# First-group bias path, prep-tile loads and TensorE ordering in a two-layer per-category / per-expert kernel written with explicit semaphores

A Trainium2 kernel in raw Bass, reviewed for correctness before it was run.

## The reference

~~~python
import numpy as np
import jax
import jax.numpy as jnp
def _softmax(x, axis=-1):
    return jax.nn.softmax(x, axis=axis)
def _gelu(x):
    return jax.nn.gelu(x, approximate=True)
def _silu(x):
    return jax.nn.silu(x)
def _sigmoid(x):
    return jax.nn.sigmoid(x)
def _layernorm(x, axis=-1, eps=1e-05):
    m = jnp.mean(x, axis=axis, keepdims=True)
    v = jnp.var(x, axis=axis, keepdims=True)
    return (x - m) / jnp.sqrt(v + eps)
def _scatter_add(tgt, idx, src, axis=0):
    return tgt.at[idx].add(src)
def _segment_sum(src, seg, n):
    return jax.ops.segment_sum(src, seg, n)
kernel_name = 'mk_cond_resid_d2_seqx_r2_81a4c7'
def setup_inputs(seed: int=0):
    np.random.seed(seed)
    _w = jnp.asarray
    def _rec_inputs():
        import jax
        import jax.numpy as jnp
        _rk = jax.random.key(seed)
        x = -0.0003929 + 0.9999 * jax.random.normal(jax.random.fold_in(_rk, 1), (64, 128, 512), jnp.float32)
        _lenS = 128 - jax.random.randint(jax.random.fold_in(_rk, 7), (64,), 0, max(1, 128 // 4) + 1, jnp.int32)
        _lenS2 = 128 - jax.random.randint(jax.random.fold_in(_rk, 8), (64,), 0, max(1, 128 // 4) + 1, jnp.int32)
        itok_B_0_63 = jax.random.randint(jax.random.fold_in(_rk, 11), (64,), 0, 64, jnp.int32)
        itok_B_0_15 = jax.random.randint(jax.random.fold_in(_rk, 12), (64,), 0, 16, jnp.int32)
        return (x, itok_B_0_63, itok_B_0_15)
    x, itok_B_0_63, itok_B_0_15 = _rec_inputs()
    def _L0_cond_setup():
        import jax, jax.numpy as jnp
        import numpy as np
        NUM_CATEGORIES = 64
        INPUT_DIM = 512
        HIDDEN_DIM = 512
        B = 128
        S = 64
        key = jax.random.key(seed)
        kx, kc, kw = jax.random.split(key, 3)
        x = jax.random.normal(kx, (B, S, INPUT_DIM), dtype=jnp.float32)
        cat_ids = jax.random.randint(kc, (B,), 0, NUM_CATEGORIES, dtype=jnp.int32)
        W = 0.02 * jax.random.normal(kw, (NUM_CATEGORIES, INPUT_DIM, HIDDEN_DIM), dtype=jnp.float32)
        b = jnp.zeros((NUM_CATEGORIES, HIDDEN_DIM), dtype=jnp.float32)
        return {'x': x, 'cat_ids': cat_ids, 'W': W, 'b': b}
    _L0_cond_all = _L0_cond_setup()
    _L0_cond_in = {k: v for k, v in _L0_cond_all.items() if k in ('W', 'b')}
    del _L0_cond_all
    def _L1_cond_setup():
        import jax, jax.numpy as jnp
        import numpy as np
        B, N, DIM = (32, 512, 512)
        HID = 2048
        PART = 128
        OUT = 512
        SHARED = OUT - PART
        E = 16
        key = jax.random.key(seed)
        ks = jax.random.split(key, 8)
        s = 0.02
        return {'x': jax.random.normal(ks[0], (B, N, DIM), dtype=jnp.float32), 'indices': jax.random.randint(ks[1], (B,), 0, E, dtype=jnp.int64), 'fc1_w': jax.random.normal(ks[2], (HID, DIM), dtype=jnp.float32) * s, 'fc1_b': jnp.zeros((HID,), dtype=jnp.float32), 'fc2_w': jax.random.normal(ks[3], (SHARED, HID), dtype=jnp.float32) * s, 'fc2_b': jnp.zeros((SHARED,), dtype=jnp.float32), 'experts_w': jax.random.normal(ks[4], (E, PART, HID), dtype=jnp.float32) * s, 'experts_b': jnp.zeros((E, PART), dtype=jnp.float32)}
    _L1_cond_all = _L1_cond_setup()
    _L1_cond_in = {k: v for k, v in _L1_cond_all.items() if k in ('fc1_w', 'fc1_b', 'fc2_w', 'fc2_b', 'experts_w', 'experts_b')}
    del _L1_cond_all
    return {'x': x, 'itok_B_0_63': itok_B_0_63, 'itok_B_0_15': itok_B_0_15, 'L0_cond_W': _L0_cond_in['W'], 'L0_cond_b': _L0_cond_in['b'], 'L1_cond_fc1_w': _L1_cond_in['fc1_w'], 'L1_cond_fc1_b': _L1_cond_in['fc1_b'], 'L1_cond_fc2_w': _L1_cond_in['fc2_w'], 'L1_cond_fc2_b': _L1_cond_in['fc2_b'], 'L1_cond_experts_w': _L1_cond_in['experts_w'], 'L1_cond_experts_b': _L1_cond_in['experts_b']}
def reference(x, itok_B_0_63, itok_B_0_15, L0_cond_W, L0_cond_b, L1_cond_fc1_w, L1_cond_fc1_b, L1_cond_fc2_w, L1_cond_fc2_b, L1_cond_experts_w, L1_cond_experts_b):
    import jax
    import jax.numpy as jnp
    def _L0_cond_ref(x, cat_ids, W, b):
        import jax, jax.numpy as jnp
        import numpy as np
        NUM_CATEGORIES = 64
        INPUT_DIM = 512
        HIDDEN_DIM = 512
        B = 128
        S = 64
        selected_W = W[cat_ids]
        selected_b = b[cat_ids]
        out = jnp.einsum('bsd,bdh->bsh', x, selected_W) + selected_b[:, None, :]
        return out
    def _L1_cond_ref(x, indices, fc1_w, fc1_b, fc2_w, fc2_b, experts_w, experts_b):
        import jax, jax.numpy as jnp
        import numpy as np
        B, N, DIM = (32, 512, 512)
        HID = 2048
        PART = 128
        OUT = 512
        SHARED = OUT - PART
        E = 16
        h = jax.nn.gelu(jnp.einsum('bnd,hd->bnh', x, fc1_w) + fc1_b, approximate=False)
        shared = jnp.einsum('bnh,sh->bns', h, fc2_w) + fc2_b
        We = experts_w[indices]
        be = experts_b[indices]
        expert_x = jnp.einsum('bnh,bph->bnp', h, We) + be[:, None, :]
        return jnp.concatenate([shared, expert_x], axis=-1)
    x = x + _L0_cond_ref(x, itok_B_0_63, L0_cond_W, L0_cond_b)
    x = x + _L1_cond_ref(x, itok_B_0_15, L1_cond_fc1_w, L1_cond_fc1_b, L1_cond_fc2_w, L1_cond_fc2_b, L1_cond_experts_w, L1_cond_experts_b)
    return x
_drawn_inputs = setup_inputs
def setup_inputs(seed=0):
    import zlib
    import numpy as np
    out = dict(_drawn_inputs(seed))
    spreads = {'L0_cond_b': (0.0, 0.1),
     'L1_cond_fc1_b': (0.0, 0.1),
     'L1_cond_fc2_b': (0.0, 0.1),
     'L1_cond_experts_b': (0.0, 0.1)}
    factors = {}
    for name, (base, spread) in spreads.items():
        noise = np.random.default_rng([zlib.crc32(name.encode()), seed]).standard_normal(out[name].shape)
        drawn = base * np.exp(spread * noise) if base else spread * noise
        out[name] = jnp.asarray(drawn.astype(out[name].dtype))
    for name, factor in factors.items():
        out[name] = (out[name] * factor).astype(out[name].dtype)
    return out
~~~

## The kernel before

This version deadlocked:

~~~text
DeadlockException: Deadlock detected!
simulate(): machine quiescent with 17 timeline(s) still parked — deadlock:
  core 0 I-2117: parked on SemWait { wait: SyncWait { sync_type: semaphore, id: 111, ant_name: Some("x_in"), wait_mode: sem_ge_imm, wait_value: Some(16), wait_reg: None }, receive_overhead_ns: 8 }
  core 0 I-2336: parked on SemWait { wait: SyncWait { sync_type: semaphore, id: 107, ant_name: Some("w_in1"), wait_mode: sem_ge_imm, wait_value: Some(80), wait_reg: None }, receive_overhead_ns: 4 }
  core 0 I-3010: parked on SemWait { wait: SyncWait { sync_type: semaphore, id: 135, ant_name: Some("w_hi"), wait_mode: sem_ge_imm, wait_value: Some(18), wait_reg: None }, receive_overhead_ns: 7 }
  core 0 I-3011: parked on DeviceAcquire { device: Engine { engine: DVE, component: WAIT_STAGE }, role: OTHER, parts: DeviceParts { mask: 65535, mode: 0 } }
  core 0 I-3013: parked on DeviceAcquire { device: Engine { engine: DVE, component: WAIT_STAGE }, role: OTHER, parts: DeviceParts { mask: 65535, mode: 0 } }
  core 0 I-3015: parked on DeviceAcquire { device: Engine { engine: DVE, component: WAIT_STAGE }, role: OTHER, parts: DeviceParts { mask: 65535, mode: 0 } }
  core 0 I-3017: parked on DeviceAcquire { device: Engine { engine: DVE, component: WAIT_STAGE }, role: OTHER, parts: DeviceParts { mask: 65535, mode: 0 } }
  core 0 I-3019: parked on DeviceAcquire { device: Engine { engine: DVE, component: WAIT_STAGE }, role: OTHER, parts: DeviceParts { mask: 65535, mode: 0 } }
[cut]
~~~

~~~python
import concourse.bass as bass
from concourse import mybir
from contextlib import ExitStack
F32 = mybir.dt.float32
F32R = mybir.dt.float32r
I32 = mybir.dt.int32
ALU = mybir.AluOpType
ACT = mybir.ActivationFunctionType
P = 128
DGE_SCRATCH = 1024
def build(nc, x, cat_ids, exp_ids, l0_w, l0_b, fc1_w, fc1_b, fc2_w, fc2_b, exp_w, exp_b, out):
    B, S, D = x.shape
    HID = fc1_w.shape[0]
    SHARED = fc2_w.shape[0]
    PART = exp_w.shape[1]
    assert S == P and PART == P and D == 4 * P and SHARED + PART == D
    GB = 4
    NG = B // GB
    KD = D // P
    NC = HID // P
    assert NC == GB * KD
    NS = SHARED // P
    NQ = HID // D
    QUAD = 4
    WSLOTS = 4
    PSLOTS = 3
    Q = 32
    NPREP = NC + NS * NQ
    ctx = ExitStack()
    with ctx:
        def sb(name, shape, dt=F32):
            return ctx.enter_context(nc.sbuf_tensor(name, shape, dt))
        def pb(name):
            return ctx.enter_context(nc.psum_tensor(name, [P, 512], F32))
        def sem(name):
            return ctx.enter_context(nc.semaphore(name))
        w1 = sb("w1", [P, 2, KD, HID], F32R)
        W2_SIZE = 2 * NC * SHARED
        RING_SIZE = 2 * 2 * (GB // 2) * (3 * P)
        w2e = sb("w2e", [P, W2_SIZE + RING_SIZE], F32R)
        w2 = w2e[:, 0:W2_SIZE].rearrange("p (w c n) -> p w c n", w=2, c=NC)
        ring = w2e[:, W2_SIZE:].rearrange("p (s w q v n) -> p s w q v n", s=2, w=2, q=GB // 2, v=3)
        b1 = sb("b1", [P, NC])
        b2_all = sb("b2_all", [P, SHARED])
        ident = sb("ident", [P, P])
        cats = sb("cats", [1, B], I32)
        exps = sb("exps", [1, B], I32)
        w_raw = sb("w_raw", [P, WSLOTS, D])
        w_split = sb("w_split", [P, 2, 2, D], F32R)
        x_raw = sb("x_raw", [P, D])
        x_blocks = sb("x_blocks", [P, D])
        x_whole_t = sb("x_whole_t", [P, D])
        x_t = sb("x_t", [P, 2, KD, S], F32R)
        b0_all = sb("b0_all", [P, D])
        y = sb("y", [P, GB, D])
        y_t = sb("y_t", [P, 2, KD, GB, S], F32R)
        prep_raw = sb("prep_raw", [P, 2, D])
        g_raw = sb("g_raw", [P, 2, GB * S])
        h = sb("h", [P, 2, 2, GB * S], F32R)
        e_blocks = sb("e_blocks", [P, 2, GB, QUAD * P])
        e_whole = sb("e_whole", [P, GB * P])
        b1_rows = e_blocks[0:NC, 1, 0, 0:P]
        be_all = sb("be_all", [P, GB, PART])
        resid = sb("resid", [P, GB, D])
        ps_out = [pb(f"ps_out{b}") for b in range(GB)]
        ps_h = pb("ps_h")
        ps_y = pb("ps_y")
        ps_e = pb("ps_e")
        ps_t = pb("ps_t")
        consts_in = sem("consts_in")
        cats_in = sem("cats_in")
        exps_in = sem("exps_in")
        prep_in = [sem(f"prep_in{i}") for i in range(PSLOTS)]
        w_in = [sem(f"w_in{i}") for i in range(WSLOTS)]
        x_blocks_in = sem("x_blocks_in")
        x_in = sem("x_in")
        first_x_in = [sem(f"first_x_in{b}") for b in range(GB)]
        b0_in = sem("b0_in")
        be_in = sem("be_in")
        e_in = [sem(f"e_in{i}") for i in range(2)]
        out_stored = sem("out_stored")
        ident_zeroed = sem("ident_zeroed")
        ident_ready = sem("ident_ready")
        xb_ready = sem("xb_ready")
        resid_ready = sem("resid_ready")
        b1_turned = sem("b1_turned")
        prep_turned = sem("prep_turned")
        x_turned = sem("x_turned")
        y_turned = sem("y_turned")
        e_turned = sem("e_turned")
        l0_done = sem("l0_done")
        fc1_done = sem("fc1_done")
        fc2_done = sem("fc2_done")
        b1_ready = sem("b1_ready")
        prep_hi = sem("prep_hi")
        w_hi = sem("w_hi")
        x_hi = sem("x_hi")
        y_hi = sem("y_hi")
        e_hi = sem("e_hi")
        gelu_done = sem("gelu_done")
        prep_lo = sem("prep_lo")
        w_lo = sem("w_lo")
        x_lo = sem("x_lo")
        y_lo = sem("y_lo")
        e_lo = sem("e_lo")
        h_hi = sem("h_hi")
        h_lo = sem("h_lo")
        last_ready = sem("last_ready")
        y_ready = sem("y_ready")
        out_ready = sem("out_ready")
        def after(eng, s, value):
            if not (isinstance(value, int) and value <= 0):
                eng.wait_ge(s, value)
        def first(G):
            return isinstance(G, int) and G == 0
        def fc2_tiles(q):
            return [("fc2", NS - 1, q)] + [("fc2", n, q) for n in range(NS - 1)]
        PREP = ([("fc1", m) for m in range(2)] + fc2_tiles(0) + [("fc1", m) for m in range(2, 6)] + fc2_tiles(1)
                + [("fc1", m) for m in range(6, 10)] + fc2_tiles(2) + [("fc1", m) for m in range(10, 14)]
                + fc2_tiles(3) + [("fc1", m) for m in range(14, NC)])
        PREP_FIRST = 5
        PREP_RATE = 2
        assert len(PREP) == NPREP and NPREP - PREP_FIRST <= PREP_RATE * NC
        def prep_beside(j):
            return range(PSLOTS) if j == 0 else [t for t in range(PSLOTS, PREP_FIRST) if j == 2 + KD * (t - PSLOTS + 1)]
        def prep_in_step(g, c, n):
            t = PREP_FIRST + PREP_RATE * c + n
            return t if first(g) and t < NPREP else None
        def prep_count(*tile):
            return PREP.index(tile) + 1
        def prep_bank(t):
            return ps_out[t % GB] if t < PREP_FIRST else ps_t
        def prep_slot(t):
            return t % PSLOTS if t < PREP_FIRST else t % 2
        def prep_tile(t):
            return g_raw[:, 1, :] if prep_slot(t) == 2 else prep_raw[:, prep_slot(t), :]
        def prep_earlier(t):
            return [u for u in range(t) if prep_slot(u) == prep_slot(t)]
        def prep_later(u):
            return [t for t in range(PSLOTS, NPREP) if max(prep_earlier(t)) == u]
        def prep_dst(t, half):
            if PREP[t][0] == "fc1":
                m = PREP[t][1]
                return w1[:, half, :, m * P:(m + 1) * P]
            _, n, q = PREP[t]
            return w2[:, half, 4 * q:4 * q + 4, n * P:(n + 1) * P]
        def hidden_rows(c):
            return (c % QUAD) * (NC // QUAD) + c // QUAD
        def prep_src(t):
            if PREP[t][0] == "fc1":
                m = hidden_rows(PREP[t][1])
                return fc1_w[m * P:(m + 1) * P, :]
            _, n, q = PREP[t]
            return fc2_w[n * P:(n + 1) * P, :].rearrange("p (k u h) -> u p k h", k=QUAD, h=P)[q]
        def experts_of(slot, half):
            return ring[:, slot, half, :, 0:3:2, :]
        def fc2_columns(c, slot, half, b):
            shared = (half * NC + c) * SHARED
            second = W2_SIZE + ((slot * 2 + half) * (GB // 2) + b // 2) * 3 * P + (b % 2) * P
            return bass.AP(w2e, shared, [[W2_SIZE + RING_SIZE, P], [second - shared, 2], [1, 2 * P]])
        def experts_arrived(g, quad):
            return 16 * GB * (P // Q) * (g * (NC // QUAD // 2) + quad // 2 + 1)
        def h_bank(c):
            return ps_h if c % 2 else ps_e
        def x_whole(G):
            return four(ps_t if first(G) else x_whole_t)
        def x_halves(G, b):
            return h[:, 1, :, :].rearrange("p w (k s) -> p w k s", k=KD) if first(G) and b % 2 else x_t
        def l0_bank(G, b):
            return ps_h if first(G) and b % 2 else ps_y
        def y_bank(G, b):
            if first(G):
                return ps_y if b == GB - 1 else ps_e
            return ps_e if b % 2 else ps_t
        def four(bank):
            return bank[:, :].rearrange("p (k n) -> p k n", k=4)
        def groups(eng, body):
            body(0, True)
            with eng.Fori(1, NG - 1) as g:
                body(g, True)
            body(NG - 1, False)
        block = ctx.enter_context(nc.Block())
        def load_prep(eng, t):
            if t is None:
                return
            after(eng, prep_turned, max(prep_earlier(t), default=-1) + 1)
            dst = prep_tile(t) if PREP[t][0] == "fc1" else prep_tile(t).rearrange("p (k h) -> p k h", k=QUAD)
            eng.dma_start(dst, prep_src(t)).then_inc(prep_in[prep_slot(t)], 16)
        @block.sync
        def _(sp):
            def index(table, position, count):
                return sp.value_load(table[0:1, bass.ds(position, 1)], min_val=0, max_val=count - 1)
            def load_x(G, b):
                after(sp, y_ready, G * GB + b)
                sp.dma_start(x_raw[:, :], x[bass.ds(G * GB + b, 1), :, :].rearrange("o s d -> (o s) d"))\
                  .then_inc(x_in, 16)
            def load_first_x(b):
                sp.dma_start(resid[:, b, :], x[b, :, :]).then_inc(first_x_in[b], 16)
            def load_x_blocks(G, b):
                after(sp, x_turned, G * GB + b)
                for i in range(P // Q):
                    src = x[bass.ds(G * GB + b, 1), :, :].rearrange("o (j q) (k i r) -> i q k (o j) r", q=Q, k=KD, r=Q)[i]
                    sp.dma_start(x_blocks[i * Q:(i + 1) * Q, :].rearrange("q (k j r) -> q k j r", k=KD, r=Q), src)\
                      .then_inc(x_blocks_in, 16)
            def load_l0(G, b, k):
                if k == 0:
                    load_l0.cat = index(cats, G * GB + b, l0_w.shape[0])
                    if not first(G):
                        load_x_blocks(G, b)
                after(sp, w_lo, G * NC + b * KD + k - WSLOTS + 1)
                sp.dma_start(w_raw[:, k, :], l0_w[bass.ds(load_l0.cat, 1), k * P:(k + 1) * P, :]
                             .rearrange("o d n -> (o d) n")).then_inc(w_in[k], 16)
                if k == 0:
                    after(sp, xb_ready, G * GB + b)
                    sp.dma_start(b0_all[:, :], l0_b[bass.ds(load_l0.cat, 1), :].to_broadcast([P, D]))\
                      .then_inc(b0_in, 16)
                if k == 2 and not first(G):
                    load_x(G, b)
            def load_experts(g, quad, idx, batches):
                after(sp, e_turned, g * NC + QUAD * (quad - 1))
                if first(g) and quad == 1:
                    sp.wait_ge(b1_turned, 1)
                for b in batches:
                    for i in range(P // Q):
                        src = exp_w[bass.ds(idx[b], 1), :, :]\
                            .rearrange("o (j q) (c u i r) -> u i q c (o j) r", q=Q, c=QUAD, i=P // Q, r=Q)[quad, i]
                        sp.dma_start(e_blocks[i * Q:(i + 1) * Q, quad % 2, b, :]
                                     .rearrange("q (c j r) -> q c j r", c=QUAD, r=Q), src).then_inc(e_in[quad % 2], 16)
            def load_expert_bias(g, idx):
                after(sp, resid_ready, g * GB)
                for b in range(GB):
                    sp.dma_start(be_all[:, b, :], exp_b[bass.ds(idx[b], 1), :].to_broadcast([P, PART]))\
                      .then_inc(be_in, 16)
            def store(g):
                for b in range(GB):
                    after(sp, out_ready, g * GB + b + 1)
                    sp.dma_start(out[bass.ds(g * GB + b, 1), :, :].rearrange("o s d -> (o s) d"), resid[:, b, :])\
                      .then_inc(out_stored, 16)
            sp.dma_start(cats[:, :], cat_ids.rearrange("(o n) -> o n", o=1)).then_inc(cats_in, 16)
            load_first_x(0)
            sp.wait_ge(cats_in, 16)
            first_experts = []
            for j in range(NC):
                load_l0(0, j // KD, j % KD)
                for t in prep_beside(j):
                    for u in prep_later(t):
                        load_prep(sp, u)
                if j % KD == KD - 2 and j // KD + 1 < GB:
                    load_first_x(j // KD + 1)
                if j == KD:
                    sp.wait_ge(exps_in, 16)
                if KD <= j < KD + GB:
                    first_experts.append(index(exps, j - KD, exp_w.shape[0]))
                if j == 1:
                    sp.dma_start(exps[:, :], exp_ids.rearrange("(o n) -> o n", o=1)).then_inc(exps_in, 16)
                    sp.dma_start(b1_rows, fc1_b.rearrange("(c p) -> c p", p=P)).then_inc(consts_in, 16)
                    sp.dma_start(b2_all[:, :], fc2_b.rearrange("(o n) -> o n", o=1).to_broadcast([P, SHARED]))\
                      .then_inc(consts_in, 16)
            load_l0(1, 0, 0)
            load_experts(0, 0, first_experts, range(GB))
            load_expert_bias(0, first_experts)
            def body(g, more):
                idx = first_experts if first(g) else [index(exps, g * GB + b, exp_w.shape[0]) for b in range(GB)]
                for c in range(NC):
                    if c % QUAD in (1, 2):
                        batches = range(2) if c % QUAD == 1 else range(2, GB)
                        if c + QUAD < NC:
                            load_experts(g, c // QUAD + 1, idx, batches)
                        elif more:
                            if c % QUAD == 1:
                                next_idx = [index(exps, (g + 1) * GB + b, exp_w.shape[0]) for b in range(GB)]
                            load_experts(g + 1, 0, next_idx, batches)
                    if more and c == NC - 1:
                        load_expert_bias(g + 1, next_idx)
                    for n in range(PREP_RATE):
                        for u in prep_later(prep_in_step(g, c, n)):
                            load_prep(sp, u)
                    if c == WSLOTS and not first(g):
                        store(g - 1)
                    if more and not (first(g) and c == 0):
                        load_l0(g + 1, c // KD, c % KD)
                if not more:
                    store(g)
            groups(sp, body)
            sp.wait_ge(out_stored, 16 * B)
        @block.gpsimd
        def _(pool):
            nc.gpsimd.memset(ident[:, :], 0.0).then_inc(ident_zeroed, 1)
            pool.wait_ge(ident_zeroed, 1)
            nc.gpsimd.affine_select(out=ident[:, :], in_=ident[:, :], compare_op=ALU.not_equal, fill=1.0,
                                    base=0, pattern=[[-1, P]], channel_multiplier=1).then_inc(ident_ready, 1)
            def add_b0(G, b):
                if first(G):
                    pool.wait_ge(first_x_in[b], 16)
                    after(pool, y_ready, b)
                    source = resid[:, b, :]
                else:
                    after(pool, x_in, 16 * ((G - 1) * GB + b + 1))
                    source = x_raw[:, :]
                after(pool, b0_in, 16 * (G * GB + b + 1))
                nc.gpsimd.tensor_tensor(x_raw[:, :], source, b0_all[:, :], ALU.add).then_inc(xb_ready, 1)
            def add_out_bias(G, b):
                after(pool, y_turned, G * GB + b + 1)
                after(pool, out_stored, G * GB * 16)
                if first(G) and b == 0:
                    pool.wait_ge(x_turned, GB)
                if b == 0:
                    after(pool, be_in, (G + 1) * GB * 16)
                nc.gpsimd.tensor_tensor(resid[:, b, 0:SHARED], y[:, b, 0:SHARED], b2_all[:, :], ALU.add)
                nc.gpsimd.tensor_tensor(resid[:, b, SHARED:D], y[:, b, SHARED:D], be_all[:, b, :], ALU.add)\
                    .then_inc(resid_ready, 1)
            for b in range(GB):
                add_b0(0, b)
            pool.wait_ge(consts_in, 16 * 2)
            def body(g, more):
                for step, b in (("x", 0), ("y", 0), ("x", 1), ("y", 1), ("y", 2), ("y", 3), ("x", 2), ("x", 3)):
                    if step == "y":
                        add_out_bias(g, b)
                    elif more:
                        add_b0(g + 1, b)
            groups(pool, body)
        @block.scalar
        def _(act):
            def w_high(G, j):
                after(act, w_in[j % WSLOTS], 16 * (G * (NC // WSLOTS) + j // WSLOTS + 1))
                after(act, l0_done, G * NC + j - 1)
                nc.scalar.copy(w_split[:, j % 2, 0, :], w_raw[:, j % WSLOTS, :]).then_inc(w_hi, 1)
            def x_high(G, b):
                after(act, x_turned, G * GB + b + 1)
                after(act, l0_done, G * NC + (b - 1 if first(G) else b) * KD)
                nc.scalar.copy(x_halves(G, b)[:, 0, :, :], x_whole(G)).then_inc(x_hi, 1)
            def y_high(G, b):
                after(act, y_turned, G * GB + b + 1)
                nc.scalar.copy(y_t[:, 0, :, b, :], four(y_bank(G, b))).then_inc(y_hi, 1)
            def e_high(g, c):
                after(act, e_turned, g * NC + c + 1)
                after(act, fc2_done, (g * NC + c - 1) * GB)
                nc.scalar.copy(experts_of(c % 2, 0), e_whole[:, :].rearrange("p (q v n) -> p q v n", q=GB // 2, v=2))\
                    .then_inc(e_hi, 1)
            def prep_high(t):
                if t is None:
                    return
                act.wait_ge(prep_turned, t + 1)
                nc.scalar.copy(prep_dst(t, 0), four(prep_bank(t))).then_inc(prep_hi, 1)
            def gelu(g, c):
                after(act, fc1_done, g * NC + c + 1)
                after(act, h_lo, g * NC + c - 1)
                nc.scalar.activation(g_raw[:, c % 2, :], h_bank(c)[:, :], ACT.Gelu, bias=b1[:, hidden_rows(c):hidden_rows(c) + 1])\
                    .then_inc(gelu_done, 1)
            for t in range(PSLOTS):
                load_prep(act, t)
            act.wait_ge(ident_ready, 1)
            nc.scalar.activation(g_raw[:, 0, 0:1], ident[:, 0:1], ACT.Gelu)
            for j in range(NC):
                if j > 0 and j + 1 < NC:
                    w_high(0, j + 1)
                if j % KD == 1 and j > KD:
                    y_high(0, j // KD - 1)
                if j % KD == KD - 1 and j + 1 < NC:
                    x_high(0, j // KD + 1)
                for t in prep_beside(j):
                    if t == PSLOTS - 1:
                        x_high(0, 0)
                        w_high(0, 0)
                        w_high(0, 1)
                    prep_high(t)
                if j == 2:
                    act.wait_ge(b1_turned, 1)
                    nc.scalar.copy(b1[:, :], ps_e[:, 0:NC]).then_inc(b1_ready, 1)
            y_high(0, GB - 1)
            act.wait_ge(b1_ready, 1)
            def body(g, more):
                for c in range(NC):
                    if more:
                        w_high(g + 1, c)
                        if c % KD == 0:
                            x_high(g + 1, c // KD)
                    e_high(g, c)
                    gelu(g, c)
                    for n in range(PREP_RATE):
                        prep_high(prep_in_step(g, c, n))
                if more:
                    for b in range(GB):
                        y_high(g + 1, b)
            groups(act, body)
        @block.vector
        def _(dve):
            def minus(dst, whole, high):
                return nc.vector.tensor_tensor(dst, whole, high.bitcast(F32), ALU.subtract)
            def prep_low(t):
                if t is None:
                    return
                dve.wait_ge(prep_hi, t + 1)
                minus(prep_dst(t, 1), four(prep_bank(t)), prep_dst(t, 0)).then_inc(prep_lo, 1)
            def w_low(G, j):
                after(dve, w_hi, G * NC + j + 1)
                minus(w_split[:, j % 2, 1, :], w_raw[:, j % WSLOTS, :], w_split[:, j % 2, 0, :]).then_inc(w_lo, 1)
            def turn_x(G, b):
                after(dve, x_blocks_in, 16 * (P // Q) * ((G - 1) * GB + b + 1))
                after(dve, x_lo, G * GB + b)
                nc.vector.transpose(x_whole_t[:, :], x_blocks[:, :]).then_inc(x_turned, 1)
            def x_low(G, b):
                after(dve, x_hi, G * GB + b + 1)
                minus(x_halves(G, b)[:, 1, :, :], x_whole(G), x_halves(G, b)[:, 0, :, :]).then_inc(x_lo, 1)
            def y_low(G, b):
                after(dve, y_hi, G * GB + b + 1)
                minus(y_t[:, 1, :, b, :], four(y_bank(G, b)), y_t[:, 0, :, b, :]).then_inc(y_lo, 1)
            def y_sum(G, b):
                after(dve, l0_done, G * NC + (b + 1) * KD)
                after(dve, xb_ready, G * GB + b + 1)
                after(dve, resid_ready, (G - 1) * GB + b + 1)
                nc.vector.tensor_tensor(y[:, b, :], l0_bank(G, b)[:, :], x_raw[:, :], ALU.add).then_inc(y_ready, 1)
            def turn_e(g, c):
                if c % QUAD == 0:
                    quad = c // QUAD
                    after(dve, e_in[quad % 2], experts_arrived(g, quad))
                after(dve, e_lo, g * NC + c)
                off = (c % QUAD) * P
                nc.vector.transpose(e_whole[:, :], e_blocks[:, (c // QUAD) % 2, :, off:off + P]).then_inc(e_turned, 1)
            def e_low(g, c):
                after(dve, e_hi, g * NC + c + 1)
                minus(experts_of(c % 2, 1), e_whole[:, :].rearrange("p (q v n) -> p q v n", q=GB // 2, v=2),
                      experts_of(c % 2, 0)).then_inc(e_lo, 1)
            def copy_last(g, c):
                after(dve, fc2_done, (g * NC + c - 1) * GB)
                if first(g) and c % 4 == 0:
                    dve.wait_ge(prep_lo, prep_count("fc2", NS - 1, c // 4))
                nc.vector.tensor_copy(ring[:, c % 2, :, :, 1, :],
                                      w2[:, :, c, SHARED - P:].unsqueeze(2).to_broadcast([P, 2, GB // 2, P]))\
                    .then_inc(last_ready, 1)
            def h_high(g, c):
                after(dve, gelu_done, g * NC + c + 1)
                after(dve, fc2_done, (g * NC + c - 1) * GB)
                nc.vector.tensor_copy(h[:, c % 2, 0, :], g_raw[:, c % 2, :]).then_inc(h_hi, 1)
            def h_low(g, c):
                after(dve, h_hi, g * NC + c + 1)
                minus(h[:, c % 2, 1, :], g_raw[:, c % 2, :], h[:, c % 2, 0, :]).then_inc(h_lo, 1)
            def result(g, b):
                after(dve, fc2_done, (g * NC + NC - 1) * GB + b + 1)
                after(dve, resid_ready, g * GB + b + 1)
                moves = [(0, 0, D)] if b % 2 else [(0, 0, 2 * P), (2 * P, 3 * P, P), (3 * P, 2 * P, P)]
                for at, bank_at, n in moves:
                    last = nc.vector.tensor_tensor(resid[:, b, at:at + n], ps_out[b][:, bank_at:bank_at + n],
                                                   resid[:, b, at:at + n], ALU.add)
                last.then_inc(out_ready, 1)
            for j in range(NC):
                if j > 0 and j + 1 < NC:
                    w_low(0, j + 1)
                if j % KD == 1 and j > KD:
                    y_low(0, j // KD - 1)
                if j % KD == KD - 1 and j + 1 < NC:
                    x_low(0, j // KD + 1)
                for t in prep_beside(j):
                    if t == PSLOTS - 1:
                        x_low(0, 0)
                        w_low(0, 0)
                        w_low(0, 1)
                    prep_low(t)
                if j % KD == KD - 1:
                    y_sum(0, j // KD)
            y_low(0, GB - 1)
            turn_e(0, 0)
            def body(g, more):
                for c in range(NC):
                    if more:
                        if c == 0:
                            turn_x(g + 1, 0)
                        w_low(g + 1, c)
                        if c % KD == 0:
                            x_low(g + 1, c // KD)
                    if c == 1 and not first(g):
                        result(g - 1, 2)
                        result(g - 1, 3)
                    copy_last(g, c)
                    e_low(g, c)
                    if c + 1 < NC:
                        turn_e(g, c + 1)
                    elif more:
                        turn_e(g + 1, 0)
                    if c == 0 and not first(g):
                        result(g - 1, 0)
                        result(g - 1, 1)
                    h_high(g, c)
                    prep_low(prep_in_step(g, c, 0))
                    if more and c % KD == KD - 1:
                        y_sum(g + 1, c // KD)
                    h_low(g, c)
                    prep_low(prep_in_step(g, c, 1))
                    if more and c % KD == KD - 2 and c + 2 < NC:
                        turn_x(g + 1, c // KD + 1)
                if more:
                    for b in range(GB):
                        y_low(g + 1, b)
            groups(dve, body)
            for b in range(GB):
                result(NG - 1, b)
        @block.tensor
        def _(pe):
            def turn(bank, tiles):
                for n, tile in enumerate(tiles):
                    last = nc.tensor.transpose(bank[:, n * P:(n + 1) * P], tile, ident[:, :])
                return last
            def turn_x(b):
                pe.wait_ge(first_x_in[b], 16)
                after(pe, x_lo, b)
                turn(ps_t, [resid[:, b, k * P:(k + 1) * P] for k in range(KD)]).then_inc(x_turned, 1)
            def turn_y(G, b):
                after(pe, y_ready, G * GB + b + 1)
                if first(G):
                    if b == 0:
                        pe.wait_ge(b1_ready, 1)
                    after(pe, y_lo, b)
                elif b == 0:
                    if first(G - 1):
                        pe.wait_ge(prep_lo, NPREP)
                elif b == 1:
                    after(pe, gelu_done, G * NC - 1)
                else:
                    after(pe, y_lo, G * GB + b - 1)
                turn(y_bank(G, b), [y[:, b, k * P:(k + 1) * P] for k in range(KD)])\
                    .then_inc(y_turned, 1)
            def turn_prep(t):
                if t is None:
                    return
                pe.wait_ge(prep_in[prep_slot(t)], 16 * (len(prep_earlier(t)) + 1))
                if t < PREP_FIRST:
                    after(pe, prep_lo, t - 3)
                else:
                    pe.wait_ge(prep_lo, t)
                    pe.wait_ge(x_lo, GB)
                turn(prep_bank(t), [prep_tile(t)[:, n * P:(n + 1) * P] for n in range(4)]).then_inc(prep_turned, 1)
            def l0_slice(G, j):
                b, k = j // KD, j % KD
                if k == 0:
                    after(pe, x_lo, G * GB + b + 1)
                    after(pe, y_ready, G * GB + (b - 1 if first(G) else b))
                after(pe, w_lo, G * NC + j + 1)
                for n, (a, w) in enumerate(((0, 0), (0, 1), (1, 0))):
                    last = nc.tensor.matmul(l0_bank(G, b)[:, :], x_halves(G, b)[:, a, k, :], w_split[:, j % 2, w, :],
                                            start=(k == 0 and n == 0), stop=(k == KD - 1 and n == 2))
                last.then_inc(l0_done, 1)
            def fc1(g, c):
                if c == 0:
                    after(pe, y_lo, (g + 1) * GB)
                if first(g):
                    pe.wait_ge(prep_lo, prep_count("fc1", c))
                after(pe, gelu_done, g * NC + c - 1)
                for k in range(KD):
                    for n, (a, w) in enumerate(((0, 0), (1, 0), (0, 1))):
                        last = nc.tensor.matmul(h_bank(c)[:, :], w1[:, w, k, c * P:(c + 1) * P],
                                                y_t[:, a, k, :, :].rearrange("p b s -> p (b s)"),
                                                start=(k == 0 and n == 0), stop=(k == KD - 1 and n == 2))
                last.then_inc(fc1_done, 1)
            def fc2(g, c):
                after(pe, h_lo, g * NC + c + 1)
                after(pe, e_lo, g * NC + c + 1)
                after(pe, last_ready, g * NC + c + 1)
                if first(g) and c % 4 == 0:
                    pe.wait_ge(prep_lo, prep_count("fc2", NS - 2, c // 4))
                for b in range(GB):
                    if c == 0:
                        after(pe, out_ready, (g - 1) * GB + b + 1)
                    for n, (a, w) in enumerate(((0, 0), (0, 1), (1, 0))):
                        last = nc.tensor.matmul(ps_out[b][:, :], h[:, c % 2, a, b * S:(b + 1) * S],
                                                fc2_columns(c, c % 2, w, b),
                                                start=(c == 0 and n == 0), stop=(c == NC - 1 and n == 2))
                    last.then_inc(fc2_done, 1)
            pe.wait_ge(ident_ready, 1)
            for j in range(NC):
                for t in prep_beside(j):
                    if t == PSLOTS - 1:
                        turn_x(0)
                    turn_prep(t)
                l0_slice(0, j)
                if j % KD == KD - 2 and j // KD + 1 < GB:
                    turn_x(j // KD + 1)
                if j % KD == 0 and j > 0:
                    turn_y(0, j // KD - 1)
                if j == 2:
                    pe.wait_ge(consts_in, 16 * 2)
                    nc.tensor.transpose(ps_e[:, 0:NC], b1_rows, ident[0:NC, 0:NC]).then_inc(b1_turned, 1)
            turn_y(0, GB - 1)
            def body(g, more):
                for c in range(NC):
                    fc1(g, c)
                    turn_prep(prep_in_step(g, c, 0))
                    if c == NC - 1:
                        if more:
                            l0_slice(g + 1, c)
                            turn_y(g + 1, 0)
                            turn_y(g + 1, 1)
                        fc2(g, c - 1)
                        if more:
                            turn_y(g + 1, 2)
                            turn_y(g + 1, 3)
                    else:
                        if c >= 1:
                            fc2(g, c - 1)
                        turn_prep(prep_in_step(g, c, 1))
                        if more:
                            l0_slice(g + 1, c)
                fc2(g, NC - 1)
            groups(pe, body)
_INS = ["x", "itok_B_0_63", "itok_B_0_15", "L0_cond_W", "L0_cond_b", "L1_cond_fc1_w", "L1_cond_fc1_b",
        "L1_cond_fc2_w", "L1_cond_fc2_b", "L1_cond_experts_w", "L1_cond_experts_b"]
def kernel(**inputs):
    import numpy as np
    import concourse.bacc as bacc
    from concourse.bass_utils import run_bass_kernel_spmd
    nc = bacc.Bacc("TRN2", target_bir_lowering=False, num_devices=1, dynamic_dma_scratch_size=DGE_SCRATCH)
    arrays, args = {}, []
    for name in _INS:
        a = np.ascontiguousarray(inputs[name])
        arrays[f"in_{name}"] = a
        args.append(nc.dram_tensor(f"in_{name}", a.shape, mybir.dt.from_np(a.dtype), kind="ExternalInput").ap())
    result = nc.dram_tensor("out_0", arrays["in_x"].shape, F32, kind="ExternalOutput").ap()
    build(nc, *args, result)
    r = run_bass_kernel_spmd(nc, [arrays], core_ids=[0])
    return r.results[0]["out_0"]
~~~

## The change

The change takes the waits for the transposed weight tiles off the SP queue: ScalarE now issues each later prep load itself, right after it has copied out the tile that held the same slot. The first group's layer-0 bias becomes a one-row matmul accumulated into the product, so the setup phase needs neither the broadcast bias nor the Pool add, and `y_sum` reads x straight from `resid`. The first experts are spread over the setup loop, and the layer-0 slices of later groups run on TensorE in pairs. Scratch for the bias rows and the ones vector is borrowed from buffers that are idle during setup.

~~~diff
--- before.py
+++ after.py
@@ -58,30 +58,35 @@
         g_raw = sb("g_raw", [P, 2, GB * S])
         h = sb("h", [P, 2, 2, GB * S], F32R)
         e_blocks = sb("e_blocks", [P, 2, GB, QUAD * P])
         e_whole = sb("e_whole", [P, GB * P])
-        b1_rows = e_blocks[0:NC, 1, 0, 0:P]
+        b1_rows = x_raw[0:NC, 0:P]
+        b0_rows = e_blocks[0:1, 1, :, :]
+        ones = g_raw[0:1, 0, P:2 * P]
         be_all = sb("be_all", [P, GB, PART])
         resid = sb("resid", [P, GB, D])
         ps_out = [pb(f"ps_out{b}") for b in range(GB)]
         ps_h = pb("ps_h")
         ps_y = pb("ps_y")
         ps_e = pb("ps_e")
         ps_t = pb("ps_t")
-        consts_in = sem("consts_in")
+        b1_in = sem("b1_in")
+        b2_in = sem("b2_in")
         cats_in = sem("cats_in")
         exps_in = sem("exps_in")
         prep_in = [sem(f"prep_in{i}") for i in range(PSLOTS)]
         w_in = [sem(f"w_in{i}") for i in range(WSLOTS)]
         x_blocks_in = sem("x_blocks_in")
         x_in = sem("x_in")
         first_x_in = [sem(f"first_x_in{b}") for b in range(GB)]
         b0_in = sem("b0_in")
+        b0_rows_in = [sem(f"b0_rows_in{b}") for b in range(GB)]
         be_in = sem("be_in")
         e_in = [sem(f"e_in{i}") for i in range(2)]
         out_stored = sem("out_stored")
         ident_zeroed = sem("ident_zeroed")
         ident_ready = sem("ident_ready")
+        ones_ready = sem("ones_ready")
         xb_ready = sem("xb_ready")
         resid_ready = sem("resid_ready")
         b1_turned = sem("b1_turned")
         prep_turned = sem("prep_turned")
@@ -209,20 +214,22 @@
                         load_x_blocks(G, b)
                 after(sp, w_lo, G * NC + b * KD + k - WSLOTS + 1)
                 sp.dma_start(w_raw[:, k, :], l0_w[bass.ds(load_l0.cat, 1), k * P:(k + 1) * P, :]
                              .rearrange("o d n -> (o d) n")).then_inc(w_in[k], 16)
-                if k == 0:
-                    after(sp, xb_ready, G * GB + b)
+                if k == 0 and first(G):
+                    sp.dma_start(b0_rows[:, b, :], l0_b[bass.ds(load_l0.cat, 1), :]).then_inc(b0_rows_in[b], 16)
+                elif k == 0:
+                    after(sp, xb_ready, (G - 1) * GB + b)
                     sp.dma_start(b0_all[:, :], l0_b[bass.ds(load_l0.cat, 1), :].to_broadcast([P, D]))\
                       .then_inc(b0_in, 16)
                 if k == 2 and not first(G):
                     load_x(G, b)
-            def load_experts(g, quad, idx, batches):
+            def load_experts(g, quad, idx, batches, blocks=range(P // Q)):
                 after(sp, e_turned, g * NC + QUAD * (quad - 1))
                 if first(g) and quad == 1:
-                    sp.wait_ge(b1_turned, 1)
+                    sp.wait_ge(l0_done, NC)
                 for b in batches:
-                    for i in range(P // Q):
+                    for i in blocks:
                         src = exp_w[bass.ds(idx[b], 1), :, :]\
                             .rearrange("o (j q) (c u i r) -> u i q c (o j) r", q=Q, c=QUAD, i=P // Q, r=Q)[quad, i]
                         sp.dma_start(e_blocks[i * Q:(i + 1) * Q, quad % 2, b, :]
                                      .rearrange("q (c j r) -> q c j r", c=QUAD, r=Q), src).then_inc(e_in[quad % 2], 16)
@@ -241,24 +248,24 @@
             sp.wait_ge(cats_in, 16)
             first_experts = []
             for j in range(NC):
                 load_l0(0, j // KD, j % KD)
-                for t in prep_beside(j):
-                    for u in prep_later(t):
-                        load_prep(sp, u)
                 if j % KD == KD - 2 and j // KD + 1 < GB:
                     load_first_x(j // KD + 1)
-                if j == KD:
+                if j == 2:
                     sp.wait_ge(exps_in, 16)
-                if KD <= j < KD + GB:
-                    first_experts.append(index(exps, j - KD, exp_w.shape[0]))
+                if j >= 2 and j % 2 == 0 and j // 2 <= GB:
+                    first_experts.append(index(exps, j // 2 - 1, exp_w.shape[0]))
+                if j >= 2:
+                    for n in range(2) if j >= NC - 2 else range(1):
+                        n += j - 2 + max(j - (NC - 2), 0)
+                        load_experts(0, 0, first_experts, [n // (P // Q)], [n % (P // Q)])
                 if j == 1:
                     sp.dma_start(exps[:, :], exp_ids.rearrange("(o n) -> o n", o=1)).then_inc(exps_in, 16)
-                    sp.dma_start(b1_rows, fc1_b.rearrange("(c p) -> c p", p=P)).then_inc(consts_in, 16)
-                    sp.dma_start(b2_all[:, :], fc2_b.rearrange("(o n) -> o n", o=1).to_broadcast([P, SHARED]))\
-                      .then_inc(consts_in, 16)
+                    sp.dma_start(b1_rows, fc1_b.rearrange("(c p) -> c p", p=P)).then_inc(b1_in, 16)
             load_l0(1, 0, 0)
-            load_experts(0, 0, first_experts, range(GB))
+            sp.dma_start(b2_all[:, :], fc2_b.rearrange("(o n) -> o n", o=1).to_broadcast([P, SHARED]))\
+              .then_inc(b2_in, 16)
             load_expert_bias(0, first_experts)
             def body(g, more):
                 idx = first_experts if first(g) else [index(exps, g * GB + b, exp_w.shape[0]) for b in range(GB)]
                 for c in range(NC):
@@ -271,11 +278,8 @@
                                 next_idx = [index(exps, (g + 1) * GB + b, exp_w.shape[0]) for b in range(GB)]
                             load_experts(g + 1, 0, next_idx, batches)
                     if more and c == NC - 1:
                         load_expert_bias(g + 1, next_idx)
-                    for n in range(PREP_RATE):
-                        for u in prep_later(prep_in_step(g, c, n)):
-                            load_prep(sp, u)
                     if c == WSLOTS and not first(g):
                         store(g - 1)
                     if more and not (first(g) and c == 0):
                         load_l0(g + 1, c // KD, c % KD)
@@ -289,17 +293,11 @@
             pool.wait_ge(ident_zeroed, 1)
             nc.gpsimd.affine_select(out=ident[:, :], in_=ident[:, :], compare_op=ALU.not_equal, fill=1.0,
                                     base=0, pattern=[[-1, P]], channel_multiplier=1).then_inc(ident_ready, 1)
             def add_b0(G, b):
-                if first(G):
-                    pool.wait_ge(first_x_in[b], 16)
-                    after(pool, y_ready, b)
-                    source = resid[:, b, :]
-                else:
-                    after(pool, x_in, 16 * ((G - 1) * GB + b + 1))
-                    source = x_raw[:, :]
-                after(pool, b0_in, 16 * (G * GB + b + 1))
-                nc.gpsimd.tensor_tensor(x_raw[:, :], source, b0_all[:, :], ALU.add).then_inc(xb_ready, 1)
+                after(pool, x_in, 16 * ((G - 1) * GB + b + 1))
+                after(pool, b0_in, 16 * ((G - 1) * GB + b + 1))
+                nc.gpsimd.tensor_tensor(x_raw[:, :], x_raw[:, :], b0_all[:, :], ALU.add).then_inc(xb_ready, 1)
             def add_out_bias(G, b):
                 after(pool, y_turned, G * GB + b + 1)
                 after(pool, out_stored, G * GB * 16)
                 if first(G) and b == 0:
@@ -308,11 +306,10 @@
                     after(pool, be_in, (G + 1) * GB * 16)
                 nc.gpsimd.tensor_tensor(resid[:, b, 0:SHARED], y[:, b, 0:SHARED], b2_all[:, :], ALU.add)
                 nc.gpsimd.tensor_tensor(resid[:, b, SHARED:D], y[:, b, SHARED:D], be_all[:, b, :], ALU.add)\
                     .then_inc(resid_ready, 1)
-            for b in range(GB):
-                add_b0(0, b)
-            pool.wait_ge(consts_in, 16 * 2)
+            nc.gpsimd.memset(ones, 1.0).then_inc(ones_ready, 1)
+            pool.wait_ge(b2_in, 16)
             def body(g, more):
                 for step, b in (("x", 0), ("y", 0), ("x", 1), ("y", 1), ("y", 2), ("y", 3), ("x", 2), ("x", 3)):
                     if step == "y":
                         add_out_bias(g, b)
@@ -341,8 +338,10 @@
                 if t is None:
                     return
                 act.wait_ge(prep_turned, t + 1)
                 nc.scalar.copy(prep_dst(t, 0), four(prep_bank(t))).then_inc(prep_hi, 1)
+                for u in prep_later(t):
+                    load_prep(act, u)
             def gelu(g, c):
                 after(act, fc1_done, g * NC + c + 1)
                 after(act, h_lo, g * NC + c - 1)
                 nc.scalar.activation(g_raw[:, c % 2, :], h_bank(c)[:, :], ACT.Gelu, bias=b1[:, hidden_rows(c):hidden_rows(c) + 1])\
@@ -406,11 +405,13 @@
                 after(dve, y_hi, G * GB + b + 1)
                 minus(y_t[:, 1, :, b, :], four(y_bank(G, b)), y_t[:, 0, :, b, :]).then_inc(y_lo, 1)
             def y_sum(G, b):
                 after(dve, l0_done, G * NC + (b + 1) * KD)
-                after(dve, xb_ready, G * GB + b + 1)
+                if not first(G):
+                    after(dve, xb_ready, (G - 1) * GB + b + 1)
                 after(dve, resid_ready, (G - 1) * GB + b + 1)
-                nc.vector.tensor_tensor(y[:, b, :], l0_bank(G, b)[:, :], x_raw[:, :], ALU.add).then_inc(y_ready, 1)
+                nc.vector.tensor_tensor(y[:, b, :], l0_bank(G, b)[:, :], resid[:, b, :] if first(G) else x_raw[:, :], ALU.add)\
+                    .then_inc(y_ready, 1)
             def turn_e(g, c):
                 if c % QUAD == 0:
                     quad = c // QUAD
                     after(dve, e_in[quad % 2], experts_arrived(g, quad))
@@ -534,8 +535,12 @@
                 if k == 0:
                     after(pe, x_lo, G * GB + b + 1)
                     after(pe, y_ready, G * GB + (b - 1 if first(G) else b))
                 after(pe, w_lo, G * NC + j + 1)
+                if first(G) and k == KD - 1:
+                    pe.wait_ge(ones_ready, 1)
+                    pe.wait_ge(b0_rows_in[b], 16)
+                    nc.tensor.matmul(l0_bank(G, b)[:, :], ones, b0_rows[:, b, :], start=False, stop=False)
                 for n, (a, w) in enumerate(((0, 0), (0, 1), (1, 0))):
                     last = nc.tensor.matmul(l0_bank(G, b)[:, :], x_halves(G, b)[:, a, k, :], w_split[:, j % 2, w, :],
                                             start=(k == 0 and n == 0), stop=(k == KD - 1 and n == 2))
                 last.then_inc(l0_done, 1)
@@ -576,17 +581,18 @@
                     turn_x(j // KD + 1)
                 if j % KD == 0 and j > 0:
                     turn_y(0, j // KD - 1)
                 if j == 2:
-                    pe.wait_ge(consts_in, 16 * 2)
+                    pe.wait_ge(b1_in, 16)
                     nc.tensor.transpose(ps_e[:, 0:NC], b1_rows, ident[0:NC, 0:NC]).then_inc(b1_turned, 1)
             turn_y(0, GB - 1)
             def body(g, more):
                 for c in range(NC):
                     fc1(g, c)
                     turn_prep(prep_in_step(g, c, 0))
                     if c == NC - 1:
                         if more:
+                            l0_slice(g + 1, c - 1)
                             l0_slice(g + 1, c)
                             turn_y(g + 1, 0)
                             turn_y(g + 1, 1)
                         fc2(g, c - 1)
@@ -596,9 +602,10 @@
                     else:
                         if c >= 1:
                             fc2(g, c - 1)
                         turn_prep(prep_in_step(g, c, 1))
-                        if more:
+                        if more and c % 2:
+                            l0_slice(g + 1, c - 1)
                             l0_slice(g + 1, c)
                 fc2(g, NC - 1)
             groups(pe, body)
 _INS = ["x", "itok_B_0_63", "itok_B_0_15", "L0_cond_W", "L0_cond_b", "L1_cond_fc1_w", "L1_cond_fc1_b",
~~~

## The check

The check is the build for the chip, then a run in the instruction-level simulator with its race detector on. The run must end, and the outputs must be finite and agree with the reference within bounds. The ways it can end:

A. it passes
B. a data race: two accesses to the same memory (SBUF, PSUM or DRAM) that nothing orders, a PSUM bank conflict among them
C. a semaphore race: a wait that different increments can meet, or an increment or clear that is not ordered with a wait and can change what the wait sees
D. deadlock or hang: instructions wait on each other for ever, whether the build finds the cycle, the simulator stops, or the run times out
E. NaN or inf turns up in an output or on the way
F. wrong values: finite, but they differ from the reference by more than the check allows
G. a read of memory that was never written or still holds another tile's data, or an access out of bounds
H. the build refuses the kernel: no space, an operand or instruction that the hardware rules do not allow, or a check of the builder such as low-precision accumulation
I. the chip stops the program with an error

## The review, before the run

**The old cycle.** SP stopped in `load_prep` before `load_l0(1, 0, 1)`, waiting for a turn of tile 8. That turn needed `prep_low(7)`, which sits behind `w_low(1, 1)` on VectorE, which needed that very load. Now `prep_high(t)` issues the load after `act.wait_ge(prep_turned, t + 1)`, and the wait inside `load_prep` is the same value, so it cannot block. `prep_high` runs for all 28 tiles, so tiles 3 to 27 are each loaded once. Slot 1 carries tiles 1, 4, 5, 7; tile 7 waits for 64, which matches. One load per slot is in flight at a time.

**Paired slices.** Odd c from 1 to 13 runs slices c-1 and c, and the c = 15 branch runs 14 and 15, so all 16 are covered.
- `w_high(G, j)` needs slice j-2.
- `y_sum` at c = 3 needs slice 3 in TensorE step 3. The `turn_prep(12)` before it needs `prep_low(11)`, which precedes `y_sum` on VectorE.
- `x_high` at c = 4 needs slices 0 to 3, finished in step 3.
- At c = 15 both slices precede `turn_y` and `fc2(g, 14)`. No cycle found.

**SP in the body.** `turn_x(1, 1)` at the end of VectorE step 2 needs SP to reach c = 4. Before that SP waits only for `w_lo` up to 16, `y_ready` 4 and `l0_done` 16, all met in setup. At c = 4 itself `x_turned` 5 comes from VectorE step 0.

**Borrowed scratch.**
- `b1_rows` in `x_raw`: read by the transpose at j = 2. The next writer is `load_x(1, 0)` after `y_ready` 4, which follows `l0_done` 16 on the same TensorE stream.
- `b0_rows` in `e_blocks` slot 1: the setup expert loads write slot 0. Quad 1 waits `sp.wait_ge(l0_done, NC)`, after the last bias matmul.
- `ones` in `g_raw[0:1, 0, P:2 * P]`: the warm-up Gelu writes column 0 and prep slot 2 is `g_raw[:, 1, :]`. `gelu(0, 0)` waits for `fc1_done`, later on TensorE than every bias matmul.

**`resid` in `y_sum(0, b)`.** VectorE has no direct wait on `first_x_in`, but TensorE waited for it in `turn_x(b)` before the slices that raise `l0_done`. The Pool overwrite waits for `y_turned`, which follows `y_ready`.

**Renumbered counts.** `xb_ready` now starts at group 1: `add_b0`, `y_sum` and the `b0_all` reload all use `(G - 1) * GB`. `b0_in` also starts at 16 for (1, 0). `b2_in` has one increment and one wait. Each `b0_rows_in[b]` gets exactly 16.

**Expert loads in setup.** n covers 0 to 11 for j = 2 to 13, then 12, 13 and 14, 15. That makes 16 DMAs and 256 on `e_in[0]`, as `experts_arrived(0, 0)` asks. Index b is loaded at j = 2(b+1) and first used at j = 4b+2, never later than its use.

**Bias matmul.** Operands are [1,128] and [1,512], both fp32 from partition 0, into one full bank. With `start=False` after slice k = 0 opened the bank, it adds where the written bits are set, as the Trainium skill's "PSUM — Partial Sum Buffer" describes. The result is x·W + b, then + x.

**Untested remainder.** The old run stopped early in group 0, so the looped groups were never run. Hidden order agrees between `hidden_rows`, the fc2 rearrange and the expert blocks. The swapped columns of even batches match `result`. `out_stored`, `be_in` and `e_in` counts hold over all 16 groups.

The place that deserves the least trust is the fp32 one-row matmul inside a group of float32r matmuls, together with the code past the old stop.

A 0.77, B 0.06, C 0.02, D 0.06, E 0.01, F 0.03, G 0.01, H 0.03, I 0.01

Forecast: A

## The result

The version passed the check. It also gave the right result on a Trainium2 chip.

## Why

**What the earlier version settles.** It deadlocked, and three printed waits can be counted out:
- `w_in1` at 80 is ScalarE in `w_high(1, 1)`: 16 * (1*4 + 0 + 1).
- `w_hi` at 18 is VectorE in `w_low(1, 1)`: 16 + 1 + 1.
- `x_in` at 16 is Pool in `add_b0(1, 0)`.

The SP and TensorE lines are cut, so their places come from the code.

In SP's step c = 1 the `load_prep` calls stood before `load_l0(1, 0, 1)`. `prep_in_step(0, 1, 1)` is 8, and `prep_later(8)` is tile 10, so SP waited for `prep_turned` 9. On TensorE `turn_prep(8)` waits for `prep_lo` 8, which is `prep_low(7)`. On VectorE that call stands behind `w_low(1, 1)` in the same step. `w_low(1, 1)` needs `w_high(1, 1)`, and that needs the load SP had not reached.

**Why that cycle is gone.** `prep_high(t)` now ends with `load_prep(act, u)`. It has already passed `act.wait_ge(prep_turned, t + 1)`, and the load asks for the same value, so that wait cannot block ScalarE. SP no longer waits on `prep_turned` at all.

**Paired slices.** `w_split` has two slots and `w_high(G, j)` waits for slice j-2. For even c, slice c-2 runs in TensorE step c-1, so ScalarE is free in step c. Grouping by three would not fit: in group 0, `w_high(1, 2)` would need slice 0, then placed behind `turn_prep(10)`. That turn waits for `prep_low(9)`, which stands behind `w_low(1, 2)`, and so behind `w_high(1, 2)` (not run).

At c = 3, `y_sum(1, 0)` needs slice 3, which TensorE runs after `turn_prep(12)`. That turn needs `prep_low(11)`, and VectorE issues it before `y_sum`. Swapping those two lines would close a cycle (not run).

**Borrowed bytes.**
- `b0_rows`: the first quad-1 load stands behind `sp.wait_ge(l0_done, NC)`. The former `b1_turned` wait is met after j = 2, while the last bias matmul runs at j = 15. Before the quad-1 load of batch 3 at c = 2, which overwrites the row that matmul reads, SP's other waits reach only `w_lo` 14 and `x_turned` 4, so keeping it would have left a read and a write unordered (not run).
- `b1_rows`: `load_x(1, 0)` waits for `y_ready` 4. That follows `l0_done` 16, and so the transpose at j = 2 on the same engine.
- `ones`: `gelu(0, 0)` is the next writer and waits for `fc1_done`, which TensorE raises after every bias matmul. The `memset` stands before `pool.wait_ge(b2_in, 16)`. In the other order Pool would wait for an SP load placed behind slices that TensorE cannot run without `ones_ready` (not run).

**First-group sum.** `y_sum(0, b)` reads `resid[:, b, :]` with no wait on `first_x_in`. TensorE waits for it in `turn_x(b)` before the slices that raise `l0_done`. Pool overwrites `resid` only after `y_turned`, which follows `y_ready`.

**Numbers.** The bias matmul comes at k = KD - 1 with `start=False`, after k = 0 opened the bank, so it adds. The Trainium skill's "PSUM — Partial Sum Buffer" says an opening matmul clears the written bits and overwrites; with `start=True` here the first three slices' sums would be lost (not run).

**Not settled.** No run leaves out one part of the change, so it is not shown that moving the loads alone would have been enough, nor that the pairing or the bias matmul was needed to pass.

## On a chip

A simulator pass leaves open whether the chip's own state and timing agree, for instance the written-bits that a kernel inherits from earlier work on the core, which the Trainium skill's "PSUM — Partial Sum Buffer" describes. Here the version also gave the right result on a Trainium2 chip; no count of chip runs or seeds is shown.

## The review in hindsight

The forecast was right. The deciding step was tracing the old cycle to SP's `load_prep` standing before `load_l0(1, 0, 1)`, then observing that after `prep_high(t)` "the wait inside `load_prep` is the same value, so it cannot block". Working the paired slices at c = 3, 4 and 15 then closed the new deadlock risk, and the wait `sp.wait_ge(l0_done, NC)` closed the borrowed bias rows.

One step stops short of the whole of SP's step c = 4. The review names `x_turned` 5, the wait in front of the load that `turn_x(1, 1)` needs. After that load, `load_l0(1, 1, 0)` also waits for `w_lo` 17 and `xb_ready` 1. Both are safe: the first comes from `w_low(1, 0)` in VectorE step 0, the second from `add_b0(1, 0)`, whose `load_x(1, 0)` SP issues at c = 2. The review did not show this. The fp32 matmul it trusted least did no harm.

## What to carry to other kernels

When an in-order queue carries loads for two consumers, check whether a wait for one stands before a load that the other needs to satisfy that same wait. Issuing a load on the engine that has already passed the wait takes that wait off the queue; the new order still has to be traced for cycles. When scratch is lent to a new use, check that the guard of its next writer also covers the last read of the new use, and count the trip where that read happens.
